# A change to a kernel

A Trainium2 kernel in raw Bass. Each change is traced through the code before it is run; then its result is given, and at the end why.

## The inputs

From the reference program:

~~~python
kernel_name = 'mk_gps_d1_gnn_r16_05cc9f'
~~~

The reference program's inputs, by name, type and shape:

~~~text
x: float32 [625, 1024]
src: int32 [20625]
dst: int32 [20625]
L0_gnn_W: float32 [1024, 1024]
L0_gnn_a: float32 [1, 2048]
L0_mix_w_qkv: float32 [3072, 1024]
L0_mix_w_out: float32 [1024, 1024]
L0_mix_b_out: float32 [1024]
L0_ffn_router_w: float32 [8, 1024]
L0_ffn_rg: float32 [8, 1024, 4096]
L0_ffn_ru: float32 [8, 1024, 4096]
L0_ffn_rd: float32 [8, 4096, 1024]
L0_ffn_sg: float32 [1024, 8192]
L0_ffn_su: float32 [1024, 8192]
L0_ffn_sd: float32 [8192, 1024]
~~~

## The kernel

This version passes the check below. Parts that the changes do not touch are left out, as marked.

~~~python
from contextlib import ExitStack
import numpy as np
import concourse.bass as bass
from concourse import mybir
F32 = mybir.dt.float32
F32R = mybir.dt.float32r
BF16 = mybir.dt.bfloat16
F16 = mybir.dt.float16
I32 = mybir.dt.int32
U32 = mybir.dt.uint32
# ... lines 11 to 16 stand in the diff
NT = N // TP
D = 1024
KT = D // P
HALF = 512
# ... lines 21 to 41 left out
RMS_EPS = float(np.finfo(np.float32).eps)
FMAX = float(np.finfo(np.float32).max)
# ... lines 44 to 50 stand in the diff
BLK = 30
NPROD = 7
STEPS = E * Q
USED0 = RING + 1
ONE = 1
A0, X0, R0 = 0, 2, 6
T_BANK = (A0 + 1, A0)
TB = (5, 6, 7)
TB_Y = (1, 5, 0)
# ... lines 60 to 64 left out
VW = P + 2
# ... lines 66 to 79 left out
B11, B21, T1, B22, T2, T3, T4 = range(NPROD)
FACTOR_TOK = (B11, T3, T2, B21, T1, T4, B22)
BLK_HI = (B11, B21, B22, T1, T3, T2, T4)
# ... lines 83 to 99 stand in the diff
    def seeded(self, j, n):
        return 2 * (n - 1) + j + 1 if self.paired else 4 * j + n
    def silus(self, j, hf):
        return self.silu_s + (2 * hf + j if self.paired else 2 * j + hf) + 1
# ... lines 104 to 110 stand in the diff
            return SPARE if self.paired and i == F_S2 else self.b0 + FACTOR_RAW[i]
# ... lines 112 to 118 stand in the diff
def build(nc, x, src, dst, W, a, w_qkv, w_out, b_out, router_w, rg, ru, rd, sg, su, sd, out):
    ctx = ExitStack()
    sems = {}
    def sem(name):
# ... lines 123 to 129 stand in the diff
        off = cursor[0] if at is None else at
        if at is None:
            cursor[0] += size
# ... lines 133 to 138 stand in the diff
    pos_u = place("pos_u", [P, 2, 8], U32)
    wts = place("wts", [TP, 2, 8], F32)
# ... lines 141 to 151 left out
    c_hi, c_lo = [None] * RING, [None] * RING
    for i in (2, 3, 4, 5, 6):
        c_hi[i] = place(f"c_hi{i}", [P, 1024], F32R)
        c_lo[i] = place(f"c_lo{i}", [P, 1024], F32R)
# ... lines 156 to 162 left out
        c_hi[i] = place(f"c_hi{i}", [P, 1024], F32R)
        c_lo[i] = place(f"c_lo{i}", [P, 1024], F32R)
# ... lines 165 to 169 left out
    sh_hi = place("sh_hi", [P, 2, NP2], F32R)
    sh_lo_at = here()
    sh_lo = place("sh_lo", [P, 2, NP2], F32R)
    s_gate = place("s_gate", [P, 2, NP2], F32, at=sh_at)
    s_up = place("s_up", [P, 2, NP2], F32, at=sh_lo_at)
# ... lines 175 to 183 left out
    cursor[0] = raw_at
# ... lines 185 to 189 left out
    cursor[0] = a_at
# ... lines 191 to 194 left out
    cursor[0] = shared_at + 2 * 16384
# ... lines 196 to 203 left out
    cursor[0] = conv_at
# ... lines 205 to 236 left out
    cursor[0] = late_at
# ... lines 238 to 248 left out
    cursor[0] = k_at
# ... lines 250 to 259 left out
    cursor[0] = tail_at
# ... lines 261 to 267 left out
    S = [place(f"S{i}", [TP, NT, E // 2, CAP], BF16, at=at) for i, at in enumerate((eout_at, eout_at))]
    assert NT * E // 2 * CAP * 2 <= 4096
    cursor[0] = hT_at
# ... lines 271 to 285 left out
    PS = [ctx.enter_context(nc.psum_tensor(f"ps{b}", [P, HALF], F32)) for b in range(8)]
# ... lines 287 to 325 left out
        t, half = divmod(j, 2)
# ... lines 327 to 337 left out
    def turned_y(j, whole=False):
        bank = PS[TB_Y[j % 3]]
# ... lines 340 to 342 left out
    def raw_at_(q, b):
        return raw[(q * BLK + b) % RAW]
    def raw_sem(q, b):
# ... lines 346 to 351 stand in the diff
            return wT_hi[g % 2][:, ks, :], wT_lo[g % 2][:, ks, :], quarter(g)[:, ks, :]
# ... lines 353 to 360 left out
    block = ctx.enter_context(nc.Block())
    @block.sync
    def _(sp):
        sp.dma_start(src_i[:, 0:EC], src[0:P * EC].rearrange("(p c) -> p c", p=P)).then_inc(sem("src_in"), 16)
        sp.wait_ge(sem("pad_set"), 2)
        sp.dma_start(src_i[0:REST, EC:ECP], src[P * EC:NE].rearrange("(p c) -> p c", p=REST)).then_inc(sem("src_in"), 16)
        sp.wait_ge(sem("src_in"), 32)
        sp.wait_ge(sem("dst_in"), 32)
        for t in range(NT):
            for rows in (slice(0, GROWS), slice(GROWS, TP)):
                sp.dma_start(resid[rows, t, :], x_t[t, rows]).then_inc(sem("x_in"), 16)
        for n, v in enumerate(loads):
            if n >= 2:
# ... lines 374 to 386 stand in the diff
                    sp.wait_ge(sem("lo_done"), count(e, q, U, U + order.at(F_S2) + 1))
# ... lines 388 to 394 stand in the diff
        step(0, 0, FIRST, slice(0, 6))
        for t in range(NT):
            sp.wait_ge(sem("y_done"), t + 1)
            for rows in (slice(0, GROWS), slice(GROWS, TP)):
# ... lines 399 to 405 stand in the diff
        for q in range(Q):
            step(E - 1, q, LAST if q == Q - 1 else STEP)
        SPLIT = (slice(0, GROWS), slice(GROWS, TP))
        for t in range(NT - 1):
            sp.wait_ge(sem("sd_added"), count(E - 1, Q - 1, 2 * NT, 2 * t + 2 + ONE))
            for rows in SPLIT:
                sp.dma_start(out_t[t, rows], resid[rows, t, :]).then_inc(sem("out_stored"), 16)
        for half in range(2):
            c = slice(half * HALF, (half + 1) * HALF)
            sp.wait_ge(sem("sd_added"), count(E - 1, Q - 1, 2 * NT, 2 * (NT - 1) + half + 1 + ONE))
            for rows in SPLIT:
                sp.dma_start(out_t[NT - 1, rows, c], resid[rows, NT - 1, c]).then_inc(sem("out_stored"), 16)
        sp.wait_ge(sem("out_stored"), 2 * 16 * (NT + 1))
    @block.gpsimd
    def _(pool):
        chain = [0]
        def link(ins):
            chain[0] += 1
            ins.then_inc(sem("pool_chain"), 1)
            pool.wait_ge(sem("pool_chain"), chain[0])
# ... lines 426 to 429 left out
        pool.wait_ge(sem("dst_in"), 32)
# ... lines 431 to 436 stand in the diff
                                     fill=0.0, base=0, channel_multiplier=1))
        link(nc.gpsimd.memset(ones_b[:], 1.0))
        link(nc.gpsimd.affine_select(out=tri[:], in_=ones_b[:], pattern=[[1, P]], compare_op=ALU.is_gt,
                                     fill=0.0, base=0, channel_multiplier=-1))
# ... lines 441 to 455 left out
        for t in range(NT):
            nc.gpsimd.tensor_tensor(resid[:, t, :], resid[:, t, :], b_bc[:], ALU.add).then_inc(sem("biased"), 1)
# ... lines 458 to 468 left out
        pool.sem_inc(sem("eout_clear"), 1)
# ... lines 470 to 487 left out
        for t in range(NT):
            for c in range(2):
                if t >= 2:
                    last = (LAST.s - 2, LAST.s - 1, LAST.s + F_S1, LAST.s + F_A22, LAST.s + F_S4,
                            LAST.s + F_S4)[2 * (t - 2) + c]
                    pool.wait_ge(sem("lo_done"), count(E - 1, Q - 1, U, U + last + 1))
# ... lines 494 to 498 left out
    def _(act):
# ... lines 500 to 536 left out
        def w_part(g, i):
# ... lines 538 to 540 left out
            hi, lo, w = weights_part(g, i)
# ... lines 542 to 555 left out
            act.wait_ge(sem("unit_used"), count(e, q, U, u + 1 - RING + USED0))
# ... lines 557 to 559 left out
            nc.scalar.copy(c_hi[u % RING][:], raw_at_(q, r)[:]).then_inc(sem("hi_done"), 1)
# ... lines 561 to 575 left out
        for half in range(2):
# ... lines 577 to 600 left out
        for half in range(2):
# ... lines 602 to 628 left out
        def copy_y(t):
            for half in range(2):
                act.wait_ge(sem("turned"), YT0 + 2 * t + half + 1)
                ps = turned_y(2 * t + half)
                for late, cols in enumerate(y_columns(t)):
                    if cols and not (half == 0 and late):
                        b = (B11, B21, None, B22)[2 * late + half]
                        nc.scalar.copy(f32(b)[:, :, cols[0]], ps[:, :, cols[1]]).then_inc(sem("y_copied"), 1)
# ... lines 637 to 641 left out
        def block_hi(b):
# ... lines 643 to 649 left out
            nc.scalar.copy(tok_hi[b][:], f32(b)).then_inc(sem("block_hi"), 1)
# ... lines 651 to 653 left out
        def logits_out(hf):
            act.wait_ge(sem("lgT_ps"), hf + 1)
            o, w = HALVES[hf]
            nc.scalar.copy(lgT[:, o:o + w], PS[hf][0:2 * E, 0:w]).then_inc(sem("lgT_out"), 1)
# ... lines 658 to 660 left out
        def step(e, q, order=STEP):
            def hi(u):
                if order.shared(u):
                    return factor_hi(e, q, order, order.seq[u - order.s])
# ... lines 665 to 671 stand in the diff
                nc.scalar.activation(r_h[b][:], PS[order.a_bank[b]][0:CAP, :], ACT.Silu).then_inc(sem("silu_done"), 1)
            def product_done(j, i):
                if j == 0:
                    act.wait_ge(sem("s_half"), count(e, q, NPROD, order.at(i) - order.s + 1))
                else:
                    act.wait_ge(sem("unit_used"), count(e, q, U, order.at(i) + 1 + USED0))
            def seed(j, n):
                a, c, b, d = order.banks[j]
                to = {TO_B: b, TO_C: c, TO_D: d}[n]
                product_done(j, {TO_B: F_A11, TO_C: F_S2, TO_D: F_S1}[n])
                nc.scalar.copy(PS[to][:, 0:HW], PS[a][:, 0:HW]).then_inc(sem("seeded"), 1)
            def keep_e7(j):
                product_done(j, F_S3)
                nc.scalar.copy(s_up[:, j, 0:HW], PS[order.banks[j][3]][:, 0:HW]).then_inc(sem("seeded"), 1)
            def silu_shared(j, hf):
# ... lines 687 to 689 left out
                nc.scalar.activation(s_gate[:, j, hf * HW:(hf + 1) * HW], PS[order.banks[j][2 + hf]][:, 0:HW],
                                     ACT.Silu).then_inc(sem("silu_done"), 1)
            def shared_seeds(j, *between):
                for f, n in zip((lambda: seed(j, TO_B), lambda: keep_e7(j), lambda: seed(j, TO_C),
# ... lines 694 to 696 left out
                    for u in n:
                        hi(u)
            def turned_hi(b):
# ... lines 700 to 705 stand in the diff
                               PS[A0 + half][:, 0:4 * CAP]).then_inc(sem("xg_hi"), 1)
            if order is LAST:
                for u in range(15):
                    hi(u)
# ... lines 710 to 775 left out
            for u in range(4):
                hi(u)
            shared_seeds(0, (), (4,), (5,), (6,))
            if q == 0:
# ... lines 780 to 795 stand in the diff
            for q in range(Q):
                step(e, q)
        for q in range(Q):
            step(E - 1, q, LAST if q == Q - 1 else STEP)
    @block.vector
    def _(dve):
        chain = [0]
        def link(ins):
            chain[0] += 1
            ins.then_inc(sem("dve_chain"), 1)
            dve.wait_ge(sem("dve_chain"), chain[0])
        V = nc.vector
# ... lines 808 to 814 left out
        V.tensor_scalar(dig_f[:], odd_i[:], HIGH - LOW, LOW, ALU.mult, ALU.add).then_inc(sem("idx"), 1)
        V.tensor_scalar(src_n[:], half_i[:], -1.0, None, ALU.mult).then_inc(sem("idx"), 1)
        V.tensor_scalar(dig_n[:], odd_i[:], LOW - HIGH, -LOW, ALU.mult, ALU.add).then_inc(sem("indices"), 1)
        dve.wait_ge(sem("iota_done"), 1)
        dve.wait_ge(sem("idx"), 5)
        def add_digits(gr, part):
            if part == 0:
                dve.wait_ge(sem("count_out"), gr * NT + NT)
            ts = slice(0, 3) if part == 0 else slice(3, NT)
            v = v_int[gr % 2][:].bitcast(U16).rearrange("p t (c two) -> p t c two", two=2)[:, ts]
            if gr == 0:
                V.tensor_copy(C[:, ts], v).then_inc(sem("counted"), 1)
            else:
                dve.wait_ge(sem("counted"), 2 * gr - 1 + part)
# ... lines 829 to 879 left out
        def first_sums():
            ra, rc, rd_, rb = [raw_at_(0, FIRST.b0 + r)[:] for r in (R_A11, R_A21, R_A22, R_A12)]
# ... lines 882 to 888 left out
            dve.wait_ge(sem("lo_done"), U + 2)
            V.tensor_tensor(ra, rs, ra, ALU.add).then_inc(sem("sums"), 1)
            V.tensor_tensor(rb, rb, rs, ALU.subtract).then_inc(sem("sums"), 1)
        def factor_sum(e, q, order, i):
            b11, b21, b22, b12 = [order.b0 + r for r in (R_A11, R_A21, R_A22, R_A12)]
            ra, rc, rd_, rb = [raw_at_(q, b)[:] for b in (b11, b21, b22, b12)]
# ... lines 895 to 900 left out
                dve.wait_ge(sem("lo_done"), count(e, q, U, U + order.s + F_S3 + 1))
# ... lines 902 to 906 left out
                dve.wait_ge(sem("lo_done"), count(e, q, U, U + order.s + F_A12 + 1))
# ... lines 908 to 912 left out
            dve.wait_ge(sem("hi_done"), count(e, q, U, u + 1))
            V.tensor_tensor(c_lo[u % RING][:], raw_at_(q, r)[:], c_hi[u % RING][:].bitcast(F32),
                            ALU.subtract).then_inc(sem("lo_done"), 1)
# ... lines 916 to 919 left out
            V.tensor_tensor(part[1], part[2], part[0].bitcast(F32), ALU.subtract).then_inc(sem("turned_lo"), 1)
        def w_part(g, i):
            dve.wait_ge(sem("w_hi"), w_parts(g, i))
            hi, lo, w = weights_part(g, i)
# ... lines 924 to 959 left out
        def k_map(half, t, g, between=None):
# ... lines 961 to 1024 left out
        for part in Q_PARTS[0] + Q_PARTS[1]:
# ... lines 1026 to 1043 left out
        dve.sem_inc(sem("lo_done"), U)
        for t in range(NT + 1):
            if t < NT:
                dve.wait_ge(sem("att_ps"), t + 1)
                banks = [PS[b][0:TP, 0:cnt * VW].rearrange("p (j c) -> p j c", j=cnt)
# ... lines 1049 to 1106 left out
        for t in (2, 3, 4):
# ... lines 1108 to 1111 left out
            cols, part = y_columns(t)[1]
# ... lines 1113 to 1198 left out
        dve.sem_inc(sem("rd_added"), 2)
        def routed_add(used, cleared):
            dve.wait_ge(sem("unit_used"), used)
            dve.wait_ge(sem("eout_clear"), cleared)
            for half in range(2):
                r = eout[:, half * HALF:(half + 1) * HALF]
                V.tensor_tensor(r, PS[R0 + half][0:CAP, :], r, ALU.add).then_inc(sem("rd_added"), 1)
# ... lines 1206 to 1209 left out
        def step(e, q, order=STEP):
            def lo(u):
                if order.shared(u):
                    return factor_lo(e, q, order, order.seq[u - order.s])
# ... lines 1214 to 1220 stand in the diff
                sums(F_S3)
                lo(order.s + F_A11)
                lo(order.s + F_S3)
                sums(F_S2)
                dve.wait_ge(sem("lo_done"), count(e, q, U, U + order.s + F_A11 + 1))
# ... lines 1226 to 1231 left out
                lo(order.s + F_S1)
                lo(order.s + F_A22)
                lo(order.s + F_S4)
            def routed_inner(b):
                dve.wait_ge(sem("silu_done"), count(e, q, 6, order.silu_r + b + 1))
                V.tensor_tensor(r_h[b][:], PS[order.a_bank[b] + 1][0:CAP, :], r_h[b][:], ALU.mult).then_inc(sem("h_done"), 1)
            def shared_up(j):
                a, c, b, d = order.banks[j]
                if j == 0:
                    dve.wait_ge(sem("s_half"), count(e, q, NPROD, order.at(F_A22) - order.s + 1))
                else:
                    dve.wait_ge(sem("unit_used"), count(e, q, U, order.at(F_A22) + 1 + USED0))
                dve.wait_ge(sem("seeded"), count(e, q, 8, order.seeded(j, TO_D)))
                if order is FIRST and j == 0:
                    dve.wait_ge(sem("y_stored"), 2 * 16 * NT)
# ... lines 1247 to 1261 stand in the diff
                V.tensor_tensor(hT_lo[:, s], PS[T_BANK[b]][:, 0:4 * CAP], hT_hi[:, s].bitcast(F32),
                                ALU.subtract).then_inc(sem("tlo_done"), 1)
            def tokens_lo(half):
                s = slice(half * 4 * CAP, (half + 1) * 4 * CAP)
                dve.wait_ge(sem("xg_hi"), e * 2 + (half + 1))
                V.tensor_tensor(xgT_lo[:, s], PS[A0 + half][:, 0:4 * CAP], xgT_hi[:, s].bitcast(F32),
                                ALU.subtract).then_inc(sem("xgT_ready"), 1)
# ... lines 1269 to 1275 stand in the diff
                for u in range(6):
                    lo(u)
# ... lines 1278 to 1283 stand in the diff
                turned_lo(0)
                for u in range(19, 23):
# ... lines 1286 to 1306 left out
            if order is FIRST:
# ... lines 1308 to 1359 left out
                turned_lo(1)
                lo(32)
                return
# ... lines 1363 to 1369 stand in the diff
            for u in range(7, 12):
# ... lines 1371 to 1393 stand in the diff
            step(0, q, FIRST if q == 0 else STEP)
        for e in range(1, E - 1):
# ... lines 1396 to 1400 left out
    def _(pe):
        MM = nc.tensor.matmul
        TR = nc.tensor.transpose
        def turn_tokens(n, src_, j):
            if n >= len(fill_banks(n)):
                pe.wait_ge(sem("turned_lo"), n + 1 - len(fill_banks(n)))
# ... lines 1407 to 1442 left out
        def project(g, t, l_hi, l_lo, bank):
            ts = slice(t * TP, (t + 1) * TP)
            ps = PS[bank][0:TP, :]
            hi, lo = flat(wT_hi[g % 2]), flat(wT_lo[g % 2])
# ... lines 1447 to 1462 left out
                    pe.wait_ge(sem("turned_lo"), 2 * t + 2)
# ... lines 1464 to 1552 left out
                pe.wait_ge(sem("turned_lo"), OUT0 + 2)
# ... lines 1554 to 1558 left out
        pe.sem_inc(sem("unit_used"), 3)
# ... lines 1560 to 1563 left out
                    pe.wait_ge(sem("turned_lo"), OUT0 + 2 * t + 2)
# ... lines 1565 to 1571 left out
                pe.sem_inc(sem("unit_used"), USED0 - 3)
# ... lines 1573 to 1616 left out
        def step(e, q, order=STEP):
            def split(u):
                pe.wait_ge(sem("lo_done"), count(e, q, U, U + u + 1))
            def three(out_, l_hi, l_lo, r_hi, r_lo, first, last, used=False, skip=False):
                m = MM(out_, l_hi, r_hi, start=first, stop=False, skip_group_check=skip)
                if used:
                    m.then_inc(sem("unit_used"), 1)
                MM(out_, l_hi, r_lo, start=False, stop=False, skip_group_check=skip)
                return MM(out_, l_lo, r_hi, start=False, stop=last, skip_group_check=skip)
            def routed_up(b, parts=(0, 1)):
                for i in parts:
                    for k in range(KT):
                        u = order.gate[b] + 4 * i + k // 2
                        if k % 2 == 0:
                            split(u)
                        c = slice((k % 2) * HALF, (k % 2 + 1) * HALF)
                        xs = slice(k * CAP, (k + 1) * CAP)
                        m = three(PS[order.a_bank[b] + i][0:CAP, :], xgT_hi[:, xs], xgT_lo[:, xs],
                                  c_hi[u % RING][:, c], c_lo[u % RING][:, c], k == 0, k == KT - 1,
                                  used=(order is FIRST and b == 0 and i == 0 and k == 0))
                        if k % 2:
                            m.then_inc(sem("unit_used"), 1)
            def product(j, i):
                a, c, b, d = order.banks[j]
                bank = (a, d, a, b, a, c, d)
# ... lines 1642 to 1647 left out
                if i == F_S3 and order is FIRST:
                    pe.wait_ge(sem("silu_done"), count(e, q, 6, order.silus(1, 0)))
                elif i == F_S3 and j == 1:
                    pe.wait_ge(sem("silu_done"), count(e, q, 6, order.silus(0, 1)))
                if i in after:
                    pe.wait_ge(sem("seeded"), count(e, q, 8, order.seeded(j, after[i])))
                for k in range(4):
                    col = slice(k * 256 + j * P, k * 256 + (j + 1) * P)
                    m = three(PS[bank[i]][:, 0:HW], c_hi[u % RING][:, col], c_lo[u % RING][:, col],
                              tok_hi[t][:, k, :], tok_lo[t][:, k, :], k == 0 and i not in after, k == 3,
                              skip=(i in after))
                m.then_inc(sem("unit_used" if j else "s_half"), 1)
            def products(j):
                for i in order.seq:
                    product(j, i)
            def turn_inner(b):
# ... lines 1664 to 1671 stand in the diff
                pe.wait_ge(sem("tlo_done"), count(e, q, 2, ONE))
                for half in range(2):
# ... lines 1674 to 1677 left out
            def shared_down(n, tiles=(0, 1)):
                t, half = divmod(n, 2)
                if n >= 4:
                    pe.wait_ge(sem("sd_added"), count(e, q, 2 * NT, n - 3 + ONE))
                c = slice(half * HALF, (half + 1) * HALF)
                for j in tiles:
                    u = order.sd + j
                    split(u)
                    ts = slice(t * TP, (t + 1) * TP)
                    m = three(PS[X0 + n % 4][0:TP, :], sh_hi[:, j, ts], sh_lo[:, j, ts],
                              c_hi[u % RING][:, c], c_lo[u % RING][:, c], j == 0, j == 1)
                    if n == 2 * NT - 1 and j == 0:
                        m.then_inc(sem("unit_used"), 1)
                if 1 in tiles:
                    m.then_inc(sem("sd_done"), 1)
            def routed_down(k0, k1):
                for k in range(k0, k1):
                    u = order.rd + k
                    if k % 4 == 0:
                        pe.wait_ge(sem("tlo_done"), count(e, q, 2, k // 4 + 1 + ONE))
                    split(u)
                    xs = slice(k * CAP, (k + 1) * CAP)
                    for half in range(2):
# ... lines 1701 to 1707 stand in the diff
                pe.wait_ge(sem("sd_added"), count(e, q, 2 * NT, ONE))
                routed_up(1, (0,))
                pe.wait_ge(sem("h_done"), count(e, q, 2, 1 + ONE))
# ... lines 1711 to 1714 left out
                pe.wait_ge(sem("h_done"), count(e, q, 2, 2 + ONE))
                turn_inner(1)
                routed_down(2, 8)
# ... lines 1718 to 1729 stand in the diff
            pe.wait_ge(sem("sd_added"), count(e, q, 2 * NT, ONE))
            if order is FIRST:
# ... lines 1732 to 1744 left out
                product(0, F_S4)
                product(1, F_A22)
# ... lines 1747 to 1758 stand in the diff
                        turn_expert()
                    shared_down(n, (1,) if n < 4 else (0, 1))
# ... lines 1761 to 1767 left out
                pe.wait_ge(sem("sd_added"), count(e, q, 2 * NT, 2 * NT + ONE))
                routed_up(1, (0,))
                pe.wait_ge(sem("h_done"), count(e, q, 2, 1 + ONE))
# ... lines 1771 to 1774 left out
                pe.wait_ge(sem("h_done"), count(e, q, 2, 2 + ONE))
# ... lines 1776 to 1781 left out
            pe.wait_ge(sem("rd_added"), count(e, q, 2, 2))
            products(1)
# ... lines 1784 to 1799 stand in the diff
            for q in range(Q):
                step(e, q)
# ... lines 1802 to 1812 left out
def kernel(**inputs):
    import numpy as _np
# ... lines 1815 to 1821 stand in the diff
        arrays[f"in_{name}"] = v
        args.append(nc.dram_tensor(f"in_{name}", v.shape, _mybir.dt.from_np(v.dtype), kind="ExternalInput").ap())
    res = nc.dram_tensor("out_0", (N, D), _mybir.dt.float32, kind="ExternalOutput").ap()
# ... lines 1825 to 1827 left out
~~~

## The check

Each version is built for the chip and then run in the instruction-level simulator with its race detector on. The run must end, and the outputs must be finite and agree with the reference within bounds. A version can fail by a data race, a semaphore race, a deadlock, NaN or inf, wrong values, a read of memory that it has not written, or a refusal by the build. The simulator fills memory that was never written with NaN and refuses most reads of bytes that still belong to an earlier tile.

## Change 1, to the kernel above

~~~diff
--- before.py
+++ after.py
@@ -11,6 +11,8 @@
 ALU = mybir.AluOpType
 ACT = mybir.ActivationFunctionType
 AXX = mybir.AxisListType.X
+DMA_SCRATCH = 4096
+LOW_SBUF = DMA_SCRATCH + 128
 P = 128
 N = 625
 TP = 125
@@ -44,7 +46,6 @@
 SLOPE = 0.1
 Q = 4
 RING = 7
-UNITS = 33
 U = 35
 TOGETHER = 2
 RAW = 8
@@ -83,17 +84,23 @@
 BLK_LO = (B11, B21, B22, T1, T3, T2, T4)
 BANKS = ((X0, X0 + 1, X0 + 2, X0 + 3), (R0, R0 + 1, X0 + 2, X0 + 3))
 TO_B, TO_E7, TO_C, TO_D = 1, 2, 3, 4
+DOWN_A, DOWN_B, DOWN_C, DOWN_D = (2, 6), (3, 0), (4, 7), (5, 1)
+DOWN_LAST = (7, 4)
+(D_P1A, D_P1B, D_TA, D_TB, D_P7A, D_P7B, D_P6A, D_P6B, D_P2A, D_P2B, D_P5A, D_P5B, D_P4A, D_P4B, D_P3A,
+ D_P3B) = range(1, 17)
 SPARE = 7
 class Order:
-    def __init__(self, s, gate, sd, rd, a_bank, seq=tuple(range(NPROD)), banks=BANKS, paired=False):
+    def __init__(self, s, gate, sd, rd, a_bank, seq=tuple(range(NPROD)), banks=BANKS, paired=False, sd_units=2):
         self.s, self.gate, self.sd, self.rd = s, gate, sd, rd
+        self.sd_units = sd_units
+        self.units = 31 + sd_units
         self.a_bank, self.seq, self.banks, self.paired = a_bank, seq, banks, paired
-        self.a_end = (gate[0] + 8, gate[1] + 8)
+        self.a_end = (gate[0] + 4, gate[1] + 4) if sd_units == 4 else (gate[0] + 8, gate[1] + 8)
         self.silu_s, self.silu_r = (0, 4) if s < gate[0] else (2, 0)
         self.b0 = self.block(s)
         last = {R_A11: F_S1, R_A22: F_A22, R_A12: F_S4, R_A21: F_S4}
         self.last_unit = [self.at(last[b - self.b0]) if self.b0 <= b < self.b0 + 4 else
-                          next(u for u in range(UNITS) if not self.shared(u) and self.block(u) == b)
+                          max(u for u in range(self.units) if not self.shared(u) and self.block(u) == b)
                           for b in range(BLK)]
     def at(self, i):
         return self.s + self.seq.index(i)
@@ -104,7 +111,11 @@
     def shared(self, u):
         return self.s <= u < self.s + NPROD
     def block(self, u):
-        return u if u <= self.s else u - (NPROD - 4)
+        if u <= self.s:
+            return u
+        if u < self.sd + 2 or self.sd_units == 2:
+            return u - (NPROD - 4)
+        return u - (NPROD - 4) - 2
     def raw(self, u):
         if self.shared(u):
             i = self.seq[u - self.s]
@@ -112,7 +123,7 @@
         return self.block(u)
 def count(e, q, per_step, n):
     return e * (Q * per_step) + (q * per_step + n)
-STEP = Order(s=0, gate=(7, 15), sd=23, rd=25, a_bank=(A0, R0))
+STEP = Order(s=0, gate=(7, 19), sd=15, rd=27, a_bank=(A0, X0), sd_units=4)
 FIRST = Order(s=0, sd=7, gate=(9, 17), rd=25, a_bank=(A0, X0), seq=(F_A11, F_A12, F_S3, F_S2, F_S1, F_A22, F_S4),
               banks=((X0, X0 + 1, X0 + 2, X0 + 3), (R0, R0 + 1, X0 + 3, X0 + 2)), paired=True)
 LAST = Order(s=24, gate=(0, 8), sd=31, rd=16, a_bank=(A0, X0))
@@ -123,7 +134,7 @@
         if name not in sems:
             sems[name] = ctx.enter_context(nc.semaphore(name))
         return sems[name]
-    cursor = [16512]
+    cursor = [LOW_SBUF]
     def place(name, shape, dt, at=None):
         size = int(np.prod(shape[1:])) * mybir.dt.size(dt)
         size = (size + 31) // 32 * 32
@@ -133,6 +144,12 @@
         return nc.alloc_sbuf_tensor_at(name, shape, dt, offset=off)
     def here():
         return cursor[0]
+    hs_hi = place("hs_hi", [P, 4, 2, TP], F32R)
+    hs_at = here()
+    hs_lo = place("hs_lo", [P, 4, 2, TP], F32R)
+    hs = place("hs", [P, 4, 2, TP], F32, at=hs_at)
+    p7 = place("p7", [TP, 2, HALF], F32)
+    cursor[0] = max(cursor[0], 16512)
     resid = place("resid", [TP, NT, D], F32)
     ident = place("ident", [P, P], F32)
     iotaslot = place("iotaslot", [TP, E], F32)
@@ -346,6 +363,11 @@
         return sem(f"raw_in{(q * BLK + b) % RAW}")
     def raw_full(e, q, b):
         return e * (16 * Q * BLK // RAW) + 16 * ((q * BLK + b) // RAW + 1)
+    def pair_tokens(buf, j, side):
+        return buf[:, j, 0:4 * TP].rearrange("p (a two n) -> p a two n", a=2, two=2)[:, :, side, :]
+    def kept_tokens(buf, j):
+        tiles = buf[:, j, 0:N].rearrange("p (t n) -> p t n", t=NT)
+        return tiles[:, 0:NT:2, :] if j == 0 else tiles
     def weights_part(g, i):
         ks = slice(2 * i, 2 * i + 2)
         if by_columns(g):
@@ -374,13 +396,13 @@
                 sp.wait_ge(sem("w_lo"), w_parts(2 * n - 3, 3))
             d = wl[n % 2][:].rearrange("p (k n) -> p k n", k=v.shape[1])
             sp.dma_start(d, v).then_inc(sem(f"wl_in{n % 2}"), 16)
-        def step(e, q, order=STEP, part=slice(None)):
+        def step(e, q, order=STEP, part=slice(None), before=STEP):
             gate, up = sg_v[e * Q + q], su_v[e * Q + q]
             shared = [gate[:, 0:4, :], up[:, 0:4, :], up[:, 4:8, :], gate[:, 4:8, :]]
             inner = [v[e, q * 2 + b][:, 2 * i:2 * i + 2, :] for b in range(2) for v in (rg_v, ru_v) for i in range(4)]
             down = [rd_v[e, q][:, k:k + 1, :] for k in range(8)]
             over = [sd_v[e * Q + q][:, k:k + 1, :] for k in range(2)]
-            blocks = {STEP: shared + inner + over + down, FIRST: shared + over + inner + down,
+            blocks = {STEP: shared + inner[0:8] + over + inner[8:16] + down, FIRST: shared + over + inner + down,
                       LAST: inner + down + shared + over}[order]
             for b, v in list(enumerate(blocks))[part]:
                 if order is FIRST and b == SPARE:
@@ -388,7 +410,7 @@
                 elif b >= RAW:
                     sp.wait_ge(sem("lo_done"), count(e, q, U, U + order.last_unit[b - RAW] + 1))
                 else:
-                    sp.wait_ge(sem("lo_done"), count(e, q, U, STEP.last_unit[b - RAW + BLK] + 1))
+                    sp.wait_ge(sem("lo_done"), count(e, q, U, before.last_unit[b - RAW + BLK] + 1))
                 sp.dma_start(raw_at_(q, b)[:].rearrange("p (k n) -> p k n", k=v.shape[1]),
                              v).then_inc(raw_sem(q, b), 16)
         sp.wait_ge(sem("fe_used"), FE_Q + 2 * PAIRS)
@@ -399,7 +421,7 @@
                 sp.dma_start(y_rows_t[t, rows], y[rows, t, :]).then_inc(sem("y_stored"), 16)
         step(0, 0, FIRST, slice(6, BLK))
         for q in range(1, Q):
-            step(0, q)
+            step(0, q, before=FIRST if q == 1 else STEP)
         with sp.Fori(1, E - 1) as e:
             for q in range(Q):
                 step(e, q)
@@ -431,6 +453,7 @@
         pool.dma_start(a_bc[:], a[0, :].partition_broadcast(TP)).then_inc(sem("a_in"), 16)
         pool.dma_start(rw_in[:], router_w).then_inc(sem("rw_in"), 16)
         link(nc.gpsimd.memset(tok_cur[:], 0))
+        link(nc.gpsimd.memset(p7[:], 0.0))
         nc.gpsimd.memset(pos_u[:], 0).then_inc(sem("pos_clear"), 1)
         link(nc.gpsimd.memset(ones[:], 1.0))
         link(nc.gpsimd.affine_select(out=ident[:], in_=ones[:], pattern=[[-1, P]], compare_op=ALU.is_equal,
@@ -665,7 +688,10 @@
                 r = order.raw(u)
                 act.wait_ge(raw_sem(q, r), raw_full(e, q, r))
                 act.wait_ge(sem("unit_used"), count(e, q, U, u + 1 - RING + USED0))
-                nc.scalar.copy(c_hi[u % RING][:], raw_at_(q, r)[:]).then_inc(sem("hi_done"), 1 + (U - UNITS) * (u == UNITS - 1))
+                if order is STEP and u in (order.sd + 2, order.sd + 3):
+                    act.wait_ge(sem("down_sums"), count(e, q, 4, 2 * (u - order.sd - 1)))
+                nc.scalar.copy(c_hi[u % RING][:], raw_at_(q, r)[:]).then_inc(
+                    sem("hi_done"), 1 + (U - order.units) * (u == order.units - 1))
             def silu_routed(b):
                 act.wait_ge(sem("unit_used"), count(e, q, U, order.a_end[b] + USED0))
                 act.wait_ge(sem("tlo_done"), count(e, q, 2, ONE))
@@ -700,6 +726,23 @@
                 act.wait_ge(sem("t_done"), count(e, q, 2, b + 1))
                 nc.scalar.copy(hT_hi[:, b * 4 * CAP:(b + 1) * 4 * CAP],
                                PS[T_BANK[b]][:, 0:4 * CAP]).then_inc(sem("thi_done"), 1)
+            def inner_hi(j):
+                act.wait_ge(sem("sh_mult"), count(e, q, 2, j + 1 + ONE))
+                nc.scalar.copy(kept_tokens(sh_hi, j), kept_tokens(s_up, j)).then_inc(sem("h_hi"), 1)
+            def inner_sums_hi():
+                act.wait_ge(sem("h_sums"), count(e, q, 4, 4))
+                nc.scalar.copy(hs_hi[:], hs[:]).then_inc(sem("h_hi"), 1)
+            def down_seed(n):
+                p = n % 2
+                act.wait_ge(sem("down_ps"), count(e, q, 16, (D_P1A, D_P1B, D_P6A, D_P6B, D_P5A, D_P5B)[n]))
+                if n == 1:
+                    act.wait_ge(sem("silu_done"), count(e, q, 6, order.silu_r + 1))
+                if n in (2, 3):
+                    act.wait_ge(sem("sd_added"), count(e, q, 2 * NT, (2, 1)[n - 2] + ONE))
+                if n in (4, 5):
+                    act.wait_ge(sem("p7_added"), count(e, q, 2, n - 3))
+                to = (DOWN_B, DOWN_C, DOWN_D)[n // 2][p]
+                nc.scalar.copy(PS[to][0:TP, :], PS[DOWN_A[p]][0:TP, :]).then_inc(sem("down_seeded"), 1)
             def tokens_hi(half):
                 act.wait_ge(sem("xgT_ps"), e * 2 + (half + 1))
                 nc.scalar.copy(xgT_hi[:, half * 4 * CAP:(half + 1) * 4 * CAP],
@@ -780,16 +823,31 @@
                 tokens_hi(0)
                 tokens_hi(1)
             shared_seeds(1, (7,), (8,), (9,), (10,), (11, 12), (13,))
-            for u in range(14, 21):
+            inner_hi(0)
+            inner_hi(1)
+            hi(14)
+            inner_sums_hi()
+            for u in range(15, 17):
                 hi(u)
             silu_routed(0)
-            for u in range(21, 30):
+            for u in range(17, 22):
+                hi(u)
+            down_seed(0)
+            down_seed(1)
+            hi(22)
+            for n in range(2, 6):
+                down_seed(n)
+            for u in range(23, 30):
                 hi(u)
             turned_hi(0)
             silu_routed(1)
+            for u in range(30, 32):
+                hi(u)
             turned_hi(1)
-            for u in range(30, 33):
+            for u in range(32, 35):
                 hi(u)
+        act.sem_inc(sem("h_hi"), 3)
+        act.sem_inc(sem("down_seeded"), 6)
         for q in range(Q):
             step(0, q, FIRST if q == 0 else STEP)
         with act.Fori(1, E - 1) as e:
@@ -1214,7 +1272,7 @@
                 r = order.raw(u)
                 dve.wait_ge(sem("hi_done"), count(e, q, U, u + 1))
                 V.tensor_tensor(c_lo[u % RING][:], raw_at_(q, r)[:], c_hi[u % RING][:].bitcast(F32),
-                                ALU.subtract).then_inc(sem("lo_done"), 1 + (U - UNITS) * (u == UNITS - 1))
+                                ALU.subtract).then_inc(sem("lo_done"), 1 + (U - order.units) * (u == order.units - 1))
             def sums(i):
                 factor_sum(e, q, order, i)
             def factors(between=None):
@@ -1247,15 +1305,55 @@
                 V.tensor_tensor(s_up[:, j, HW:NP2], PS[a][:, 0:HW], s_up[:, j, 0:HW], ALU.add).then_inc(sem("s_up"), 1)
                 dve.wait_ge(sem("s_up"), count(e, q, 4, 2 * j + 1 + ONE))
                 V.tensor_tensor(s_up[:, j, 0:HW], PS[c][:, 0:HW], s_up[:, j, 0:HW], ALU.add).then_inc(sem("s_up"), 1)
-            def shared_inner(j):
+            def shared_mult(j):
                 dve.wait_ge(sem("silu_done"), count(e, q, 6, order.silus(j, 1)))
                 dve.wait_ge(sem("s_up"), count(e, q, 4, 2 * j + 2 + ONE))
                 V.tensor_tensor(s_up[:, j, :], s_up[:, j, :], s_gate[:, j, :], ALU.mult).then_inc(sem("sh_mult"), 1)
+            def shared_inner(j):
+                shared_mult(j)
                 dve.wait_ge(sem("sh_mult"), count(e, q, 2, j + 1 + ONE))
                 V.tensor_copy(sh_hi[:, j, :], s_up[:, j, :]).then_inc(sem("sh_hi_done"), 1)
-                dve.wait_ge(sem("sh_hi_done"), count(e, q, 2, j + 1))
+                dve.wait_ge(sem("sh_hi_done"), 2 * (order is LAST) + j + 1)
                 V.tensor_tensor(sh_lo[:, j, :], s_up[:, j, :], sh_hi[:, j, :].bitcast(F32),
+                                ALU.subtract).then_inc(sem("sh_ready"), 1 + j)
+            def inner_sums():
+                dve.wait_ge(sem("sh_mult"), count(e, q, 2, 2 + ONE))
+                l0, r0, l1, r1 = [pair_tokens(s_up, j, side) for j in range(2) for side in range(2)]
+                V.tensor_tensor(hs[:, 0], r0, r1, ALU.add).then_inc(sem("h_sums"), 1)
+                V.tensor_tensor(hs[:, 2], l0, r0, ALU.subtract).then_inc(sem("h_sums"), 1)
+                dve.wait_ge(sem("h_sums"), count(e, q, 4, 1))
+                V.tensor_tensor(hs[:, 1], hs[:, 0], l0, ALU.subtract).then_inc(sem("h_sums"), 1)
+                dve.wait_ge(sem("h_sums"), count(e, q, 4, 3))
+                V.tensor_tensor(hs[:, 3], l1, hs[:, 1], ALU.subtract).then_inc(sem("h_sums"), 1)
+            def inner_lo(j):
+                dve.wait_ge(sem("h_sums"), count(e, q, 4, 4))
+                dve.wait_ge(sem("h_hi"), count(e, q, 3, j + 1))
+                V.tensor_tensor(kept_tokens(sh_lo, j), kept_tokens(s_up, j), kept_tokens(sh_hi, j).bitcast(F32),
                                 ALU.subtract).then_inc(sem("sh_ready"), 1)
+            def inner_sums_lo():
+                dve.wait_ge(sem("h_hi"), count(e, q, 3, 3))
+                V.tensor_tensor(hs_lo[:], hs[:], hs_hi[:].bitcast(F32), ALU.subtract).then_inc(sem("sh_ready"), 1)
+            def down_sums():
+                b = order.block(order.sd)
+                ra, rb = raw_at_(q, b), raw_at_(q, b + 1)
+                b11, b12, b21, b22 = [r[:, c * HALF:(c + 1) * HALF] for r in (ra, rb) for c in range(2)]
+                dve.wait_ge(sem("lo_done"), count(e, q, U, U + order.sd + 1))
+                V.tensor_tensor(b11, b12, b11, ALU.subtract).then_inc(sem("down_sums"), 1)
+                dve.wait_ge(raw_sem(q, b + 1), raw_full(e, q, b + 1))
+                dve.wait_ge(sem("down_sums"), count(e, q, 4, 1))
+                V.tensor_tensor(b12, b22, b12, ALU.subtract).then_inc(sem("down_sums"), 1)
+                dve.wait_ge(sem("lo_done"), count(e, q, U, U + order.sd + 2))
+                dve.wait_ge(sem("down_sums"), count(e, q, 4, 2))
+                V.tensor_tensor(b22, b22, b11, ALU.subtract).then_inc(sem("down_sums"), 1)
+                dve.wait_ge(sem("down_sums"), count(e, q, 4, 3))
+                V.tensor_tensor(b21, b21, b22, ALU.subtract).then_inc(sem("down_sums"), 1)
+            def down_add(bank, at, t, half):
+                r = resid[:, t, half * HALF:(half + 1) * HALF]
+                dve.wait_ge(sem("down_ps"), count(e, q, 16, at))
+                V.tensor_tensor(r, PS[bank][0:TP, :], r, ALU.add).then_inc(sem("sd_added"), 1)
+            def p7_add(p):
+                dve.wait_ge(sem("down_ps"), count(e, q, 16, (D_P7A, D_P7B)[p]))
+                V.tensor_tensor(p7[:, p, :], PS[DOWN_D[p]][0:TP, :], p7[:, p, :], ALU.add).then_inc(sem("p7_added"), 1)
             def turned_lo(b):
                 s = slice(b * 4 * CAP, (b + 1) * 4 * CAP)
                 dve.wait_ge(sem("thi_done"), count(e, q, 2, b + 1))
@@ -1269,7 +1367,7 @@
             def shared_add(n):
                 t, half = divmod(n, 2)
                 r = resid[:, t, half * HALF:(half + 1) * HALF]
-                dve.wait_ge(sem("sd_done"), count(e, q, 2 * NT, n + 1))
+                dve.wait_ge(sem("sd_done"), 2 * NT * (order is LAST) + n + 1)
                 V.tensor_tensor(r, PS[X0 + n % 4][0:TP, :], r, ALU.add).then_inc(sem("sd_added"), 1)
             cleared = e + (1 if q == 0 else 2)
             if order is LAST:
@@ -1278,6 +1376,10 @@
                 routed_add(count(e, q, U, USED0), cleared)
                 for u in range(6, 15):
                     lo(u)
+                for p in range(2):
+                    for half in range(2):
+                        r = resid[:, 2 * p + 1, half * HALF:(half + 1) * HALF]
+                        link(V.tensor_tensor(r, p7[:, p, :], r, ALU.add))
                 routed_inner(0)
                 for u in range(15, 19):
                     lo(u)
@@ -1363,7 +1465,7 @@
             factors()
             routed_add(count(e, q, U, USED0), cleared)
             shared_up(0)
-            shared_inner(0)
+            shared_mult(0)
             if q == 0:
                 tokens_lo(0)
                 tokens_lo(1)
@@ -1371,23 +1473,46 @@
                 lo(u)
             shared_up(1)
             lo(12)
-            shared_inner(1)
-            for u in range(13, 21):
+            shared_mult(1)
+            inner_sums()
+            lo(13)
+            inner_lo(0)
+            inner_lo(1)
+            lo(14)
+            inner_sums_lo()
+            for u in range(15, 17):
                 lo(u)
+            down_sums()
             routed_inner(0)
-            for u in range(21, 27):
+            for u in range(17, 20):
                 lo(u)
-            for n in range(2 * NT):
-                shared_add(n)
-                if n < 3:
-                    lo(27 + n)
-                if n == 3:
-                    routed_inner(1)
-                if n == 4:
-                    turned_lo(0)
+            down_add(DOWN_LAST[0], D_TA, NT - 1, 0)
+            lo(20)
+            down_add(DOWN_LAST[1], D_TB, NT - 1, 1)
+            p7_add(0)
+            p7_add(1)
+            lo(21)
+            for p in range(2):
+                down_add(DOWN_B[p], (D_P2A, D_P2B)[p], 2 * p, 0)
+            lo(22)
+            for p in range(2):
+                dve.wait_ge(sem("down_seeded"), count(e, q, 6, 5 + p))
+                down_add(DOWN_A[p], (D_P5A, D_P5B)[p], 2 * p + 1, 1)
+            for p in range(2):
+                down_add(DOWN_C[p], (D_P4A, D_P4B)[p], 2 * p + 1, 0)
+            for p in range(2):
+                down_add(DOWN_D[p], (D_P3A, D_P3B)[p], 2 * p, 1)
+            for u in range(23, 30):
+                lo(u)
+            turned_lo(0)
+            routed_inner(1)
+            for u in range(30, 32):
+                lo(u)
             turned_lo(1)
-            for u in range(30, 33):
+            for u in range(32, 35):
                 lo(u)
+        for name, n in (("down_sums", 4), ("h_sums", 4), ("p7_added", 2)):
+            dve.sem_inc(sem(name), n)
         for name in ("h_done", "sh_mult", "sh_ready", "s_up", "tlo_done", "sd_added"):
             dve.sem_inc(sem(name), ONE)
         for q in range(Q):
@@ -1664,8 +1789,6 @@
                 for k in range(4):
                     m = TR(PS[T_BANK[b]][:, k * CAP:(k + 1) * CAP], r_h[b][:, k * P:(k + 1) * P],
                            ident[0:CAP, 0:CAP])
-                    if b == 1 and k == 0 and order is STEP:
-                        m.then_inc(sem("unit_used"), 1)
                 m.then_inc(sem("t_done"), 1)
             def turn_expert():
                 pe.wait_ge(sem("xg_in"), e * 16 + 16)
@@ -1701,7 +1824,52 @@
                         c = slice(half * HALF, (half + 1) * HALF)
                         m = three(PS[R0 + half][0:CAP, :], hT_hi[:, xs], hT_lo[:, xs],
                                   c_hi[u % RING][:, c], c_lo[u % RING][:, c], k == 0, k == 7)
-                    m.then_inc(sem("unit_used"), 1 + (U - UNITS) * (u == UNITS - 1))
+                    m.then_inc(sem("unit_used"), 1 + (U - order.units) * (u == order.units - 1))
+            def down_product(bank, l_hi, l_lo, u, half, first, last=True):
+                c = slice(half * HALF, (half + 1) * HALF)
+                m = three(PS[bank][0:TP, :], l_hi, l_lo, c_hi[u % RING][:, c], c_lo[u % RING][:, c], first, last,
+                          skip=not first)
+                return m
+            def plain(j, t):
+                ts = slice(t * TP, (t + 1) * TP)
+                return sh_hi[:, j, ts], sh_lo[:, j, ts]
+            def shared_down_products():
+                s0, s1, s2, s3 = range(order.sd, order.sd + 4)
+                done = sem("down_ps")
+                def mixed(i, p):
+                    return hs_hi[:, i, p, :], hs_lo[:, i, p, :]
+                pe.wait_ge(sem("silu_done"), count(e, q, 6, 4))
+                pe.wait_ge(sem("sh_ready"), count(e, q, 3, 3 + ONE))
+                split(s0)
+                for p in range(2):
+                    down_product(DOWN_A[p], *plain(0, 2 * p), s0, 0, True).then_inc(done, 1)
+                split(s1)
+                for half in range(2):
+                    for j, u in enumerate((s0, s1)):
+                        m = down_product(DOWN_LAST[half], *plain(j, NT - 1), u, half, j == 0, j == 1)
+                        if half == 1 and j == 0:
+                            m.then_inc(sem("unit_used"), 1)
+                    m.then_inc(done, 1)
+                split(s2)
+                for p in range(2):
+                    if p == 1:
+                        pe.wait_ge(sem("h_done"), count(e, q, 2, 1 + ONE))
+                    down_product(DOWN_D[p], *mixed(2, p), s2, 1, True).then_inc(done, 1)
+                split(s3)
+                for p in range(2):
+                    pe.wait_ge(sem("down_seeded"), count(e, q, 6, 1 + p))
+                    down_product(DOWN_A[p], *mixed(1, p), s3, 1, False).then_inc(done, 1)
+                for p in range(2):
+                    down_product(DOWN_B[p], *plain(1, 2 * p), s1, 0, False).then_inc(done, 1)
+                for p in range(2):
+                    pe.wait_ge(sem("down_seeded"), count(e, q, 6, 3 + p))
+                    down_product(DOWN_A[p], *mixed(0, p), s2, 0, False).then_inc(done, 1)
+                for p in range(2):
+                    down_product(DOWN_C[p], *plain(1, 2 * p + 1), s3, 0, False).then_inc(done, 1)
+                for p in range(2):
+                    pe.wait_ge(sem("down_seeded"), count(e, q, 6, 5 + p))
+                    m = down_product(DOWN_D[p], *mixed(3, p), s1, 1, False)
+                    m.then_inc(done, 1)
             if order is LAST:
                 pe.wait_ge(sem("tlo_done"), count(e, q, 2, ONE))
                 routed_up(0)
@@ -1718,12 +1886,12 @@
                 products(0)
                 pe.wait_ge(sem("rd_added"), count(e, q, 2, 4))
                 products(1)
-                pe.wait_ge(sem("sh_ready"), count(e, q, 2, 1 + ONE))
+                pe.wait_ge(sem("sh_ready"), count(e, q, 3, 1 + ONE))
                 for n in range(4):
                     if n >= 2:
                         pe.wait_ge(sem("silu_done"), count(e, q, 6, order.silu_s + n + 1))
                     shared_down(n, (0,))
-                pe.wait_ge(sem("sh_ready"), count(e, q, 2, 2 + ONE))
+                pe.wait_ge(sem("sh_ready"), count(e, q, 3, 3 + ONE))
                 for n in range(2 * NT):
                     shared_down(n, (1,) if n < 4 else (0, 1))
                 return
@@ -1747,12 +1915,12 @@
                 product(1, F_S4)
                 pe.wait_ge(sem("S_first"), 1)
                 slot_tokens(True, range(1))
-                pe.wait_ge(sem("sh_ready"), count(e, q, 2, 1 + ONE))
+                pe.wait_ge(sem("sh_ready"), count(e, q, 3, 1 + ONE))
                 for n in range(4):
                     if n == 2:
                         pe.wait_ge(sem("silu_done"), count(e, q, 6, order.silus(1, 1)))
                     shared_down(n, (0,))
-                pe.wait_ge(sem("sh_ready"), count(e, q, 2, 2 + ONE))
+                pe.wait_ge(sem("sh_ready"), count(e, q, 3, 3 + ONE))
                 for n in range(2 * NT):
                     if n == 8:
                         pe.wait_ge(sem("tok_done"), 1)
@@ -1784,16 +1952,18 @@
             pe.wait_ge(sem("xgT_ready"), e * 2 + 2)
             pe.wait_ge(sem("tlo_done"), count(e, q, 2, ONE))
             routed_up(0)
-            pe.wait_ge(sem("s_up"), count(e, q, 4, 4 + ONE))
-            routed_up(1)
+            shared_down_products()
+            pe.wait_ge(sem("sd_added"), count(e, q, 2 * NT, 5 + ONE))
+            routed_up(1, (0,))
             pe.wait_ge(sem("h_done"), count(e, q, 2, 1 + ONE))
+            pe.wait_ge(sem("sd_added"), count(e, q, 2 * NT, 2 * NT + ONE))
             turn_inner(0)
-            pe.wait_ge(sem("sh_ready"), count(e, q, 2, 2 + ONE))
-            for n in range(2 * NT):
-                shared_down(n)
+            routed_up(1, (1,))
+            routed_down(0, 4)
             pe.wait_ge(sem("h_done"), count(e, q, 2, 2 + ONE))
             turn_inner(1)
-            routed_down(0, 8)
+            routed_down(4, 8)
+        pe.sem_inc(sem("down_ps"), 16)
         for q in range(Q):
             step(0, q, FIRST if q == 0 else STEP)
         for e in range(1, E - 1):
@@ -1815,7 +1985,7 @@
     import concourse.bacc as _bacc
     from concourse import mybir as _mybir
     from concourse.bass_utils import run_bass_kernel_spmd as _run
-    nc = _bacc.Bacc("TRN2", target_bir_lowering=False, num_devices=1)
+    nc = _bacc.Bacc("TRN2", target_bir_lowering=False, num_devices=1, dynamic_dma_scratch_size=DMA_SCRATCH)
     arrays, args = {}, []
     for name in _INS:
         v = _np.ascontiguousarray(laid_out(name, _np.asarray(inputs[name])))
~~~

### Trace

1. Hunks in order.
 - Constants: `DMA_SCRATCH`, `LOW_SBUF`; `UNITS` removed; `DOWN_*` banks and `D_*` ranks 1..16.
 - `Order`: `sd_units`, `units`, `a_end`, `block`. STEP becomes gate (7,19), sd 15, rd 27, a_bank (0,2).
 - SBUF: `hs_hi`, `hs_lo`/`hs`, `p7` below 16512.
 - Helpers `pair_tokens`, `kept_tokens`.
 - SP: block order and `before`.
 - Pool: `p7` memset.
 - ACT: `down_sums` wait, `inner_hi`, `inner_sums_hi`, `down_seed`, prepayments.
 - DVE: `shared_mult`, sums, `down_add`, `p7_add`, LAST fold of `p7`.
 - PE: `turn_inner` loses an increment; `shared_down_products`; new STEP tail; `down_ps` prepaid.
 - Host: scratch size.

2. Space: 4096+128 = 4224. `hs_hi` is 4·2·125·4 = 4000, giving 8224; `hs_lo` gives 12224; `p7` is 2·512·4 = 4096, giving 16320. That is at most 16512, and `cursor[0] = max(cursor[0], 16512)` leaves the later addresses where they were.

3. Units of STEP: 0..6 shared, 7..14 gate 0, 15..18 down, 19..26 gate 1, 27..34 rd. `block(15)=12`, `block(16)=13`, `block(17)=17-3-2=12`, `block(18)=13`, `block(19)=14`, `block(34)=29`. These match `shared + inner[0:8] + over + inner[8:16] + down`. `max(...)` makes the last reader of block 12 unit 17. `units` is 35, so the final extra `U - order.units` is 0; for FIRST and LAST it is 2. Closed for `hi_done` and `lo_done`.

4. Is the algebra right? hs0 = r0+r1, hs2 = l0-r0, hs1 = hs0-l0, hs3 = l1-hs1. The weights become T1 = b12-b11, T3 = b22-b12, T2 = b22-T1, and b21-T2. Bank A holds P1, then P1+P6, then P1+P6+P5. B is P1+P2, for the even tile, half 0. C is P1+P6 plus r1(b21-T2), for the odd tile, half 0, lacking P7. D is P1+P6+P5+P3, for the even tile, half 1. A itself serves the odd tile, half 1, also lacking P7. LAST adds `p7[:, p, :]` to both halves of tile `2 * p + 1`. The formulas are the Winograd ones, so values agree.

5. Do `hs` or `sh_lo` get overwritten while in use? `inner_lo` writes `sh_lo` over `s_up` after `h_sums` 4, when the sums have read it. `hs_lo` replaces `hs` after `h_hi` 3, when ACT has copied it. The next step's `hs` write follows DVE's own wait for `D_P3B` = 16. `p7` starts from `memset(p7[:], 0.0)` in Pool's chain; Pool raises `const_done` after it, and DVE waits on `const_done` before step (0,1). Closed.

6. Per-step totals of the new semaphores. `down_ps`: 2+2+2+2+2+2+2+2 = 16, prepaid 16. `down_seeded`: 6. `h_hi`: 3. `h_sums` and `down_sums`: 4 each. `p7_added`: 2. `sd_added`: 2+2+2+2+2 = 10 = 2·NT. `sh_ready`: 3 in STEP and 1+2 in FIRST and LAST. `sh_hi_done` and `sd_done` now run only in FIRST and LAST, and their waits use 0 and 2, or 0 and 10. All agree.

7. `unit_used`, the semaphore whose increment was removed from `turn_inner`. Before, STEP gave products(1) 7, routed_up 8+8, `shared_down` 1 (at n=9, j=0), `turn_inner` 1, and routed_down 7+3: 35. FIRST gives 7+1+1 (`used=(order is FIRST ...)`)+16+10 = 35, still true.

8. After, for STEP: products(1) 7; routed_up(0) 8, total 15; in `shared_down_products`, `if half == 1 and j == 0: m.then_inc(sem("unit_used"), 1)`, total 16. Every other product there increments only `done`. `down_product` calls `three` without `used`, and `routed_up`'s `used` is FIRST only. Units 16, 17 and 18 add nothing. routed_up(1,(0,)) and (1,(1,)) add 8, total 24. routed_down adds 8, its last being `1 + (U - order.units)` = 1. The total is 32, not 35.

9. Could a left-out line supply 3? The diff shows all that changed, and the old printed increments already made 35, so unchanged hidden lines cannot add to STEP without breaking the old count.

10. Does step (0,1) get through? ACT's `hi(22)` waits 16 over its base and is met. `hi(23..26)` wait 17..20, met by units 19..22. `hi(27..30)` wait 21..24, met. `hi(31..34)` wait 25..28, met. `silu_routed(1)` wants 23 and gets it from unit 25. The step ends with the semaphore at 8+35+32 = 75.

11. Step (0,2): base 8+70 = 78. DVE's `routed_add(count(e, q, U, USED0), cleared)` waits for 78. ACT's `hi(4)` waits 70+4+1-7+8 = 76. PE increments `unit_used` next only in products(1), after products(0), which needs all seven shared units and so units 4..6. It also waits on `rd_added`, which DVE adds in `routed_add`. PE waits on DVE and ACT, and both wait on PE. No other engine increments `unit_used` here. This is a hang on every schedule.

12. A second suspicion: `a_end` = gate+4. `silu_routed(0)` now waits for 11 units, which is only the gate half in bank 0. DVE's `routed_inner(0)` waits only on `silu_done`, then reads `PS[order.a_bank[b] + 1]`, bank 1, which units 11..14 write. DVE's earlier waits in the step give no use count past these. So nothing printed orders PE's unit 14 before the read. The Trainium skill's PSUM page requires a guard by bank and quadrant for such a pair. In time the read trails: after `lo(14)` DVE still does `inner_sums_lo`, two `lo` and four `down_sums`, while PE has unit 14 to finish. It is a real missing edge at step (0,1), but an overlap depends on the schedule.

13. Other banks: `DOWN_D[1]` = bank 1 is written after the wait on `h_done`. Bank 0 is seeded after `silu_done`. Banks 2 and 3 are reused by routed_up(1) after `sd_added` 5 and 10. Within `routed_up(1, (0,))`, bank 2 needs `DOWN_A[0]`'s addition, which is the fifth `down_add`. Closed.

14. Weighing: the missing three increments stop step (0,2) on every schedule. The bank 1 read in step (0,1) lacks an edge and could be reported earlier as a data race, but its overlap is only possible. The certain fault ranks first. The forecast is a hang on `unit_used`, with a data race as the main alternative.

Verdict before the run: it deadlocks (chance of passing: 3 in 100).

### Result

The version failed with a data race.

~~~text
PsumBankConflict: PSUM bank conflict (core 0): DVE READ(ps1) and the earlier PE WRITE(ps1) both use PSUM bank 1, partitions 0-31, and nothing orders them: the earlier instruction is PE instruction #3126 and engine DVE is only synchronized with PE instructions through #3102.
Prior Instruction I-15036 :  PE Matmult out=[dt.float32@ps1_set:[[512, 97], [1, 512]]] in=[dt.float32r@c_hi0_105_set+512:[[1024, 128], [1, 512]], dt.float32r@xgT_lo_115_set+679:[[776, 128], [1, 97]]] start_tensor_calc=False stop_tensor_calc=True tile_size=(128, 128) tile_position=(0, 0)  update:S[unit_used]++1
Current Instruction I-6436 : DVE TensorTensor wait:S[silu_done]>=11 out=[dt.float32@r_h0_116_set:[[512, 97], [1, 512]]] in=[dt.float32@ps1_set:[[512, 97], [1, 512]], dt.float32@r_h0_116_set:[[512, 97], [1, 512]]] op=AluOpType.mult  update:S[h_done]++1
~~~

## Why change 1 failed

Another version passed the same check. Against the failing version (the hunks that bear on the fault; 2 others are left out):

~~~diff
--- before.py
+++ after.py
@@ -94,6 +94,7 @@
         self.s, self.gate, self.sd, self.rd = s, gate, sd, rd
         self.sd_units = sd_units
         self.units = 31 + sd_units
+        self.down_before, self.after_down = (1, 3) if sd_units == 4 else (0, 1) if s < sd < gate[0] else (None, 0)
         self.a_bank, self.seq, self.banks, self.paired = a_bank, seq, banks, paired
         self.a_end = (gate[0] + 4, gate[1] + 4) if sd_units == 4 else (gate[0] + 8, gate[1] + 8)
         self.silu_s, self.silu_r = (0, 4) if s < gate[0] else (2, 0)
@@ -1292,6 +1293,7 @@
                 lo(order.s + F_S4)
             def routed_inner(b):
                 dve.wait_ge(sem("silu_done"), count(e, q, 6, order.silu_r + b + 1))
+                dve.wait_ge(sem("unit_used"), count(e, q, U, order.gate[b] + 8 + USED0))
                 V.tensor_tensor(r_h[b][:], PS[order.a_bank[b] + 1][0:CAP, :], r_h[b][:], ALU.mult).then_inc(sem("h_done"), 1)
             def shared_up(j):
                 a, c, b, d = order.banks[j]
@@ -1745,7 +1747,7 @@
             def three(out_, l_hi, l_lo, r_hi, r_lo, first, last, used=False, skip=False):
                 m = MM(out_, l_hi, r_hi, start=first, stop=False, skip_group_check=skip)
                 if used:
-                    m.then_inc(sem("unit_used"), 1)
+                    m.then_inc(sem("unit_used"), used)
                 MM(out_, l_hi, r_lo, start=False, stop=False, skip_group_check=skip)
                 return MM(out_, l_lo, r_hi, start=False, stop=last, skip_group_check=skip)
             def routed_up(b, parts=(0, 1)):
@@ -1758,7 +1760,7 @@
                         xs = slice(k * CAP, (k + 1) * CAP)
                         m = three(PS[order.a_bank[b] + i][0:CAP, :], xgT_hi[:, xs], xgT_lo[:, xs],
                                   c_hi[u % RING][:, c], c_lo[u % RING][:, c], k == 0, k == KT - 1,
-                                  used=(order is FIRST and b == 0 and i == 0 and k == 0))
+                                  used=(order.after_down if b == order.down_before and i == 0 and k == 0 else 0))
                         if k % 2:
                             m.then_inc(sem("unit_used"), 1)
             def product(j, i):
~~~

The message names the pair. DVE's `wait:S[silu_done]>=11` is 6+5, so this is `routed_inner(0)` of step (0,1). The PE write reads `xgT_lo` at 679 = 7·97 and `c_hi0` at 512: k = 7 of unit 14, the last matmul into bank 1.

Change 1 cut `a_end` to `gate[0] + 4` when `sd_units == 4`. `silu_routed(0)` reads only bank 0 and now waits for 11 units instead of 15. `routed_inner` reads `PS[order.a_bank[b] + 1]`, bank 1, and waits only on `silu_done`, so DVE is ordered only after unit 10. PE #3102 to #3126 is 24 instructions: 8 values of k times 3 matmuls, all of the second half. Before the change, ACT's wait on `gate + 8` carried that order to DVE.

The deciding rule comes from the message: conflicting bank uses need an order, whatever their timing. The added wait `order.gate[b] + 8 + USED0` orders them, a cure. The Trainium skill's PSUM page makes a PE write meeting a VectorE read in one bank and quadrant a hardware error with wrong data, so a run on the chip can go wrong. Whether the two would meet in time is not run.

The trace in hindsight. Step 12 found the very pair, bank 1 and unit 14, and then discounted it: "an overlap depends on the schedule". Step 14 repeated that and ranked the hang first. It was assumed without checking that the checker needs a real overlap. The check is stated to run with a race detector, and a missing order is a property of the waits: `silu_done`, then `a_end` = 11. Step 12 had already shown that no other printed wait closes it. It also falls in step (0,1), one step before the stall of step 11, so it is met first.

Step 13 closed the remaining banks without asking about `routed_inner(1)` on bank 3. By step 10's own count its 23 uses reach unit 25, leaving unit 26 unordered.

The recount of 32 instead of 35 in steps 7 to 11 holds by the code; the hang itself is not run. The passing version does not have it: `after_down` = 3 is added by `routed_up(1)`, giving 35, and with it `gate[1] + 8` = 27 lands on unit 26.

To carry over. When a wait is shortened to release one engine earlier, check every engine that was ordered through that engine's semaphore, and count an unordered PSUM bank pair as a failure at the first step that reaches it, whatever the likely timing.
